# A change to a kernel

A Trainium2 kernel in Tile for eight cores. Each change is traced through the code before it is run; then its result is given, and at the end why.

## The inputs

From the reference program:

~~~python
kernel_name = 'mk_xattn_ffn_d1_seqx_r4_bb3742'
~~~

The reference program's inputs, by name, type and shape, before any split over the cores:

~~~text
x: bfloat16 [4, 512, 512]
ctx_512: bfloat16 [4, 512, 128]
L0_xattn_W0: bfloat16 [8, 128, 64]
L0_xattn_a_self0: bfloat16 [8, 64]
L0_xattn_a_neigh0: bfloat16 [8, 64]
L0_xattn_b0: bfloat16 [8, 64]
L0_xattn_W1: bfloat16 [8, 512, 64]
L0_xattn_a_self1: bfloat16 [8, 64]
L0_xattn_a_neigh1: bfloat16 [8, 64]
L0_xattn_b1: bfloat16 [8, 64]
L0_ffn_gate_w: bfloat16 [16, 512]
L0_ffn_expert_up_w: bfloat16 [16, 704, 512]
L0_ffn_expert_down_w: bfloat16 [16, 512, 352]
L0_ffn_shared_up_w: bfloat16 [1408, 512]
L0_ffn_shared_down_w: bfloat16 [512, 704]
~~~

## The kernel

This version passes the check below. Parts that the changes do not touch are left out, as marked.

~~~python
import concourse.bass as bass
import concourse.tile as tile
from concourse import mybir
from concourse.masks import make_identity
from contextlib import ExitStack
from concourse.libnrt import PhysicalAddress, get_dma_mask_from_physical, logical_to_physical_core_id
F32 = mybir.dt.float32
BF = mybir.dt.bfloat16
I32 = mybir.dt.int32
U32 = mybir.dt.uint32
ACT = mybir.ActivationFunctionType
ALU = mybir.AluOpType
AX = mybir.AxisListType
GROUPS = [4, 4, 4, 2, 1, 1]
def input_shard_spec():
    return {
        "x": (("core_a", "core_b"), None, None),
        "ctx_512": (("core_a", "core_b"), None, None),
    }
def kernel(tc, ins, outs):
    nc = tc.nc
    x = ins["x"]
    ctx = ins["ctx_512"]
    out = outs[0]
    V = nc.vector
    S = nc.scalar
    T = nc.tensor
    with ExitStack() as es:
# ... lines 29 to 32 left out
        acc = [psA.tile([128, 512], F32, name=f"acc{t}") for t in range(2)]
        U = [psA.tile([128, 2, 256], F32, name=f"U{c}") for c in range(3)]
        M = [psA.tile([128, 512], F32, name=f"M{k}") for k in range(3)]
        gbanks = [u[:].rearrange("p a b -> p (a b)") for u in U] + [m[:] for m in M]
        gcount = [0]
        def gbank():
            gcount[0] += 1
            return gbanks[(gcount[0] - 1) % 6]
        ges = ExitStack()
        gpool = ges.enter_context(tc.sbuf_pool(name="gat", bufs=1))
        tpool = ges.enter_context(tc.sbuf_pool(name="tmp", bufs=2))
        xt = gpool.tile([128, 4, 512], BF, name="xt")
        for t in range(4):
            nc.scalar.dma_start(out=xt[:, t, :], in_=x[0, t * 128:(t + 1) * 128, :])
        ctxn = gpool.tile([128, 4, 128], BF, name="ctxn")
        nc.sync.dma_start(out=ctxn[:], in_=ctx[0].rearrange("(c p) f -> p c f", p=128))
        w0 = gpool.tile([128, 8, 64], BF, name="w0")
        nc.sync.dma_start(out=w0[:], in_=ins["L0_xattn_W0"].rearrange("h f o -> f h o"))
        bb = gpool.tile([1, 2, 512], BF, name="bb")
        nc.sync.dma_start(out=bb[:, 0], in_=ins["L0_xattn_b0"].rearrange("h o -> (h o)").unsqueeze(0))
        nc.sync.dma_start(out=bb[:, 1], in_=ins["L0_xattn_b1"].rearrange("h o -> (h o)").unsqueeze(0))
        gwn = gpool.tile([16, 512], BF, name="gwn")
        nc.sync.dma_start(out=gwn[:], in_=ins["L0_ffn_gate_w"][:, :])
        w1 = gpool.tile([128, 8, 4, 64], BF, name="w1")
        nc.sync.dma_start(out=w1[:], in_=ins["L0_xattn_W1"].rearrange("h (p c) o -> p h c o", c=4))
        av = gpool.tile([8, 2, 2, 64], BF, name="av")
        for l in range(2):
            for k, nm in enumerate(("self", "neigh")):
                nc.scalar.dma_start(out=av[:, l, k, :], in_=ins[f"L0_xattn_a_{nm}{l}"][:, :])
        pid = nc.sync.partition_id()
        offs = (pid % 2) * 256
        xo = ppool.tile([128, 2, 512], BF, name="xo")
        nc.sync.dma_start(out=xo[:], in_=x[0, bass.ds(offs, 256), :].rearrange("(t p) d -> p t d", p=128))
        offpe = (nc.tensor.partition_id() % 2) * 256
        su = wpool.tile([128, 4, 1408], BF, name="su")
        sd = wpool.tile([128, 6, 512], BF, name="sd")
        nc.sync.dma_start_transpose(out=su[:], in_=ins["L0_ffn_shared_up_w"][:, :])
        for i in range(2):
            nc.sync.dma_start_transpose(out=sd[:, 3 * i:3 * i + 2, :], in_=ins["L0_ffn_shared_down_w"][:, 352 * i:352 * i + 256])
            nc.sync.dma_start_transpose(out=sd[:, 3 * i + 2:3 * i + 3, :], in_=ins["L0_ffn_shared_down_w"][:, 352 * i + 224:352 * i + 352])
        eus, eds, where = [], [], []
        uw, dw = ins["L0_ffn_expert_up_w"], ins["L0_ffn_expert_down_w"]
        def load_group(pool, gi):
            e0 = sum(GROUPS[:gi])
            k = GROUPS[gi]
            eu = pool.tile([128, 4, k * 704], BF, name=f"eu{gi}")
            ed = pool.tile([128, 3, k * 512], BF, name=f"ed{gi}")
            nc.sync.dma_start_transpose(out=eu[:], in_=uw[e0:e0 + k].rearrange("e h d -> (e h) d"))
            dv = dw[e0:e0 + k].rearrange("e d h -> (e d) h")
            nc.sync.dma_start_transpose(out=ed[:, 0:2, :], in_=dv[:, 0:256])
            nc.sync.dma_start_transpose(out=ed[:, 2:3, :], in_=dv[:, 224:352])
            eus.append(eu)
            eds.append(ed)
            where.extend((gi, j) for j in range(k))
        for gi in range(2):
            load_group(wpool, gi)
        zz = cpool.tile([128, 512], BF, name="zz")
        nc.gpsimd.memset(zz[:], 0.0)
        ident = cpool.tile([128, 128], BF, name="ident")
        make_identity(nc, ident[:])
        ones = cpool.tile([128, 128], BF, name="ones")
        nc.gpsimd.memset(ones[:], 1.0)
        onesf = cpool.tile([1, 128], F32, name="onesf")
        nc.gpsimd.memset(onesf[:], 1.0)
        identf = cpool.tile([128, 128], F32, name="identf")
        nc.gpsimd.tensor_copy(identf[:], ident[:])
        triu = cpool.tile([128, 128], BF, name="triu")
        nc.gpsimd.affine_select(out=triu[:], in_=ones[:], pattern=[[1, 128]], compare_op=ALU.is_gt,
                                fill=0.0, base=0, channel_multiplier=-1)
        iota1 = cpool.tile([128, 256], BF, name="iota1")
        nc.gpsimd.iota(iota1[:], [[1, 256]], base=1, channel_multiplier=0, allow_small_or_imprecise_dtypes=True)
        iota16 = cpool.tile([128, 16], F32, name="iota16")
        nc.gpsimd.iota(iota16[:], [[1, 16]], base=0, channel_multiplier=0, allow_small_or_imprecise_dtypes=True)
        m32 = cpool.tile([128, 1], F32, name="m32")
        nc.gpsimd.memset(m32[:], 1.0)
        nc.gpsimd.memset(m32[0:32], 0.0)
        low = cpool.tile([128, 4, 4], F32, name="low")
# ... lines 110 to 112 left out
        y = ppool.tile([128, 2, 512], F32, name="y")
        xn = ppool.tile([128, 2, 512], BF, name="xn")
        xnT = ppool.tile([128, 4, 256], BF, name="xnT")
        posm = ppool.tile([128, 2, 16], F32, name="posm")
        cw = ppool.tile([128, 2, 16], F32, name="cw")
        ci = ppool.tile([1, 2, 16], I32, name="ci")
        sgu = [ppool.tile([128, 3, 2, 256], BF, name=f"sgu{k}") for k in range(2)]
        xgs = [ppool.tile([128, 4, 256], BF, name=f"xg{k}") for k in range(2)]
        Ps = [ppool.tile([128, 2, 256], BF, name=f"P{k}") for k in range(2)]
        yys = [ppool.tile([128, 2, 512], BF, name=f"yy{k}") for k in range(2)]
# ... lines 123 to 127 left out
        oh = gpool.tile([128, 4, 512], BF, name="oh")
        ohT = gpool.tile([128, 4, 512], BF, name="ohT")
        zT = gpool.tile([128, 512], BF, name="zT")
        h = gpool.tile([128, 4, 4, 128], BF, name="h")
        gT = gpool.tile([128, 4, 256], BF, name="gT")
        gw = gpool.tile([128, 4, 16], F32, name="gw")
        gwb = gpool.tile([128, 4, 16], BF, name="gwb")
        csb = gpool.tile([128, 16], F32, name="csb")
        junk = gpool.tile([128, 512], BF, name="junk")
        xm4 = gpool.tile([128, 4], F32, name="xm4")
        xs2 = gpool.tile([128, 4], F32, name="xs2")
        ssq = gpool.tile([128, 2, 4], F32, name="ssq")
        viol = gpool.tile([128, 2], F32, name="viol")
        flag = gpool.tile([1, 1], I32, name="flag")
        def warm(n):
            for _ in range(n):
                T.matmul(acc[1][:], lhsT=zz[:, 0:128], rhs=zz[:], start=True, stop=True)
        def elu_act(ps):
            r = tpool.tile([128, 512], F32, name="elu_r")
            S.activation(out=r[:], in_=ps, func=ACT.Relu, scale=-1.0)
            S.activation(out=r[:], in_=r[:], func=ACT.Exp, scale=-1.0)
            return r
        ms_ = tc.manual_schedule(engines={mybir.EngineType.PE, mybir.EngineType.Activation, mybir.EngineType.DVE, mybir.EngineType.Pool})
        es.enter_context(ms_)
        dgs, zps, hps, rel = {}, {}, {}, {}
        def stA(t):
            mx = tpool.tile([128, 8], F32, name="mx")
            V.max(out=mx[:], in_=xt[:, t, :])
            nc.gpsimd.tensor_copy(xm4[:, t:t + 1], mx[:, 0:1])
            cnt = tpool.tile([128, 1], F32, name="cnt")
            V.tensor_scalar(out=oh[:, t, :], in0=xt[:, t, :], scalar1=mx[:, 0:1], scalar2=0.0,
                            op0=ALU.is_equal, op1=ALU.add, accum_out=cnt[:])
            rc = tpool.tile([128, 1], F32, name="rc")
            V.reciprocal(rc[:], cnt[:])
            dg = tpool.tile([128, 128], BF, name="dg")
            V.tensor_scalar(out=dg[:], in0=ident[:], scalar1=rc[:], scalar2=None, op0=ALU.mult)
            dgs[t] = dg
        def stB(t):
            b = gbank()
            for c in range(4):
                T.matmul(b[:, c * 128:(c + 1) * 128], lhsT=oh[:, t, c * 128:(c + 1) * 128], rhs=dgs[t][:], start=True, stop=True)
            S.copy(ohT[:, :, t * 128:(t + 1) * 128], b.rearrange("p (a b) -> p a b", a=4))
        def stC(t):
            b = gbank()
            for c in range(4):
                T.matmul(b[:, 0:128], lhsT=ctxn[:, c, :], rhs=ohT[:, c, t * 128:(t + 1) * 128], start=(c == 0), stop=(c == 3))
            V.tensor_copy(zT[:, t * 128:(t + 1) * 128], b[:, 0:128])
        def stD(t):
            b = gbank()
            T.matmul(b, lhsT=ones[0:1, :], rhs=bb[:, 0], start=True, stop=False)
            T.matmul(b, lhsT=zT[:, t * 128:(t + 1) * 128], rhs=w0[:].rearrange("p h o -> p (h o)"), start=False, stop=True)
            rel[t] = (elu_act(b), b)
        def stE(t):
            r, b = rel[t]
            V.scalar_tensor_tensor(out=h[:, t].rearrange("q c p -> q p c"), in0=r[:].rearrange("q (p c) -> q p c", c=4),
                                   scalar=-1.0, in1=b.rearrange("q (p c) -> q p c", c=4), op0=ALU.add, op1=ALU.max)
        for t in range(4):
            S.activation(out=junk[:], in_=xt[:, t, :], func=ACT.Square, accum_out=xs2[:, t:t + 1])
        warm(14)
        stA(0)
        stB(0)
        stA(1)
        warm(1)
        stC(0)
        stB(1)
        stD(0)
        stA(2)
        stC(1)
        stB(2)
        stD(1)
        stE(0)
        stA(3)
        stC(2)
        stB(3)
        stD(2)
        stE(1)
        stC(3)
        b = gbank()
        for c in range(4):
            T.matmul(b[:, c * 16:(c + 1) * 16], lhsT=gwn[:, c * 128:(c + 1) * 128], rhs=ident[:16, :16], start=True, stop=True)
        stD(3)
        stE(2)
        S.copy(gw[:].rearrange("p a b -> p (a b)"), b[:, 0:64])
        S.copy(gwb[:].rearrange("p a b -> p (a b)"), b[:, 0:64])
        wsq = gpool.tile([128, 8, 4, 64], BF, name="wsq")
        w0sq = gpool.tile([128, 512], BF, name="w0sq")
        asq = gpool.tile([8, 2, 128], F32, name="asq")
        an2 = gpool.tile([8, 2], F32, name="an2")
        wn2 = gpool.tile([1, 2, 8], F32, name="wn2")
        kk = gpool.tile([1, 2], F32, name="kk")
        kb = gpool.tile([128, 2], F32, name="kb")
        S.activation(out=wsq[:].rearrange("p h c o -> p (h c o)"), in_=w1[:].rearrange("p h c o -> p (h c o)"), func=ACT.Square)
        S.activation(out=w0sq[:], in_=w0[:].rearrange("p h o -> p (h o)"), func=ACT.Square)
        S.activation(out=asq[:].rearrange("p l f -> p (l f)"), in_=av[:].rearrange("p l k o -> p (l k o)"), func=ACT.Square)
        for c in range(4):
            S.activation(out=junk[:, 0:128], in_=ctxn[:, c, :], func=ACT.Square, accum_out=ssq[:, 0, c:c + 1])
        bw = [gbank(), gbank()]
        def norms():
            T.matmul(bw[0][0:1, :], lhsT=ones[:, 0:1], rhs=w0sq[:], start=True, stop=True)
            for c in range(4):
                T.matmul(bw[1][0:1, :].rearrange("p (h o) -> p h o", o=64), lhsT=ones[:, 0:1], rhs=wsq[:, :, c, :], start=(c == 0), stop=(c == 3))
            for l in range(2):
                V.tensor_reduce(out=wn2[:, l], in_=bw[l][0:1, :].rearrange("p (h o) -> p h o", o=64), axis=AX.X, op=ALU.add)
            V.tensor_reduce(out=an2[:], in_=asq[:], axis=AX.X, op=ALU.add)
        def check1():
            b = gbank()
            for l in range(2):
                T.matmul(b[0:1, 8 * l:8 * l + 8], lhsT=an2[:, l:l + 1], rhs=identf[0:8, 0:8], start=True, stop=True)
            V.tensor_tensor(out=wn2[:].rearrange("p l h -> p (l h)"), in0=wn2[:].rearrange("p l h -> p (l h)"), in1=b[0:1, 0:16], op=ALU.mult)
            V.tensor_reduce(out=kk[:], in_=wn2[:], axis=AX.X, op=ALU.max)
            return b
        def check1b(b):
            T.matmul(b[:, 16:18], lhsT=onesf[:], rhs=kk[:], start=True, stop=True)
            V.tensor_copy(kb[:], b[:, 16:18])
        def check2():
            bnd = tpool.tile([128, 2, 4], F32, name="bnd")
            V.tensor_tensor(out=bnd[:], in0=ssq[:], in1=kb[:].unsqueeze(2).to_broadcast([128, 2, 4]), op=ALU.mult)
            yield
            V.tensor_tensor(out=cl[:], in0=cl[:], in1=cr[:], op=ALU.is_lt)
            yield
            V.tensor_reduce(out=viol[:, 1:2], in_=bnd[:].rearrange("p l t -> p (l t)"), axis=AX.X, op=ALU.max)
            yield
            V.tensor_reduce(out=viol[:, 0:1], in_=cl[:].rearrange("p k t -> p (k t)"), axis=AX.X, op=ALU.add)
            yield
            V.tensor_scalar(out=viol[:, 1:2], in0=viol[:, 1:2], scalar1=117000.0, scalar2=viol[:, 0:1], op0=ALU.is_gt, op1=ALU.add)
            b = gbank()
            T.matmul(b[0:1, 32:33], lhsT=viol[:, 1:2], rhs=onesc[:], start=True, stop=True)
            yield
            yield
            yield
            V.tensor_scalar(out=flag[:], in0=b[0:1, 32:33], scalar1=0.0, scalar2=None, op0=ALU.add)
        onesc = gpool.tile([128, 1], F32, name="onesc")
        G = nc.gpsimd
        G.memset(onesc[:], 1.0)
        p1 = gpool.tile([128, 4], F32, name="p1")
        p2 = gpool.tile([128, 4], F32, name="p2")
        cl = gpool.tile([128, 2, 4], F32, name="cl")
        cr = gpool.tile([128, 2, 4], F32, name="cr")
        half_ = gpool.tile([128, 4, 256], F32, name="half_")
# ... lines 267 to 272 left out
        G.tensor_scalar(out=p1[:], in0=xs1, scalar1=1.0 / 512, scalar2=None, op0=ALU.mult)
        G.tensor_tensor(out=p2[:], in0=xm4[:], in1=p1[:], op=ALU.subtract)
        G.tensor_tensor(out=p1[:], in0=p1[:], in1=p1[:], op=ALU.mult)
        G.tensor_scalar(out=xs2[:], in0=xs2[:], scalar1=1.0001 / 512, scalar2=None, op0=ALU.mult)
        G.tensor_tensor(out=p1[:], in0=xs2[:], in1=p1[:], op=ALU.subtract)
        G.tensor_scalar(out=cr[:, 0], in0=p1[:], scalar1=3.7, scalar2=3.7e-5, op0=ALU.mult, op1=ALU.add)
        G.tensor_tensor(out=cl[:, 0], in0=p2[:], in1=p2[:], op=ALU.mult)
        G.tensor_tensor(out=cl[:, 1], in0=xm4[:], in1=xm4[:], op=ALU.mult)
        G.tensor_scalar(out=cr[:, 1], in0=cl[:, 0], scalar1=2.0 ** -14, scalar2=None, op0=ALU.mult)
        gp = [gbank(), gbank()]
        for c in range(4):
            if c == 3:
                stE(3)
            for f in range(4):
                T.matmul(gp[f // 2][:, (f % 2) * 256:(f % 2 + 1) * 256], lhsT=h[:, c, f, :], rhs=ohT[:, c, bass.ds(offpe, 256)],
                         start=(c == 0 and f % 2 == 0), stop=(c == 3), skip_group_check=True)
        for f in range(2):
            (S.copy if f else V.tensor_copy)(gT[:, 2 * f:2 * f + 2, :].rearrange("p a b -> p (a b)"), gp[f])
        b = gbank()
        for c in range(4):
            T.matmul(b[:, 0:16], lhsT=ones[:], rhs=gwb[:, c, :], start=(c == 0), stop=(c == 3))
        S.copy(csb[:], b[:, 0:16])
        for c in range(4):
            S.activation(out=junk[:].rearrange("q (c p) -> q c p", c=4), in_=h[:, c], func=ACT.Square, accum_out=ssq[:, 1, c:c + 1])
        norms()
        bk = check1()
        ops_ = [gbank(), gbank()]
        for t in range(2):
            T.matmul(ops_[t], lhsT=ones[0:1, :], rhs=bb[:, 1], start=True, stop=False)
        mv = tpool.tile([128, 2, 2], F32, name="mv")
        ve = tpool.tile([128, 2], F32, name="ve")
        rs = tpool.tile([128, 2], F32, name="rs")
        sh = tpool.tile([128, 2], I32, name="sh")
        q = tpool.tile([128, 2], F32, name="q")
        u = tpool.tile([128, 2, 2], F32, name="u")
        nmean = tpool.tile([128, 2], F32, name="nmean")
        nb = tpool.tile([128, 2], F32, name="nb")
        v = tpool.tile([128, 2, 16], F32, name="v")
        rb = gbank()
        raws = [rb[:, 0:16], rb[:, 16:32]]
        yTs = []
        def l1a(t):
            for f in range(4):
                T.matmul(ops_[t].rearrange("q (h o) -> q h o", o=64), lhsT=gT[:, f, t * 128:(t + 1) * 128], rhs=w1[:, :, f, :], start=False, stop=(f == 3))
            r = elu_act(ops_[t])
            e1 = tpool.tile([128, 512], F32, name="e1")
            V.scalar_tensor_tensor(out=e1[:], in0=r[:], scalar=-1.0, in1=ops_[t], op0=ALU.add, op1=ALU.max)
            V.tensor_tensor(out=y[:, t, :], in0=e1[:], in1=xo[:, t, :], op=ALU.add)
            st = tpool.tile([128, 6], F32, name="st")
            V.bn_stats(out=st[:], in_=y[:, t, :])
            V.bn_aggr(out=mv[:, t], in_=st[:])
        def l1b(t):
            yp = gbank()
            for c in range(4):
                T.transpose(yp[:, c * 128:(c + 1) * 128], y[:, t, c * 128:(c + 1) * 128], identf[:])
            yT = tpool.tile([128, 4, 128], F32, name="yT")
            S.copy(yT[:].rearrange("p a b -> p (a b)"), yp)
            yTs.append(yT)
        def l1c(t):
            raw = raws[t]
            for c in range(4):
                T.matmul(raw, lhsT=yTs[t][:, c, :], rhs=gw[:, c, :], start=(c == 0), stop=(c == 3))
        l1a(0)
        check1b(bk)
        l1a(1)
        warm(2)
        l1b(0)
        warm(6)
        l1b(1)
        l1c(0)
        warm(3)
        l1c(1)
        def newton(fill):
            V.tensor_scalar(out=nmean[:], in0=mv[:, :, 0], scalar1=-1.0, scalar2=None, op0=ALU.mult)
            next(fill, None)
            V.tensor_scalar(out=ve[:], in0=mv[:, :, 1], scalar1=1e-5, scalar2=None, op0=ALU.add)
            next(fill, None)
            V.tensor_scalar(out=sh[:], in0=ve[:].bitcast(I32), scalar1=1, scalar2=None, op0=ALU.logical_shift_right)
            next(fill, None)
            V.tensor_scalar(out=rs[:].bitcast(I32), in0=sh[:], scalar1=-1.0, scalar2=float(0x5f3759df), op0=ALU.mult, op1=ALU.add)
            next(fill, None)
            V.tensor_tensor(out=q[:], in0=rs[:], in1=rs[:], op=ALU.mult)
            next(fill, None)
            V.tensor_tensor(out=q[:], in0=q[:], in1=ve[:], op=ALU.mult)
            next(fill, None)
            V.scalar_tensor_tensor(out=u[:, :, 0], in0=q[:], scalar=3.0, in1=rs[:], op0=ALU.subtract, op1=ALU.mult)
            next(fill, None)
            V.tensor_tensor(out=q[:], in0=u[:, :, 0], in1=u[:, :, 0], op=ALU.mult)
            next(fill, None)
            V.tensor_tensor(out=q[:], in0=q[:], in1=ve[:], op=ALU.mult)
            next(fill, None)
            V.scalar_tensor_tensor(out=u[:, :, 1], in0=q[:], scalar=12.0, in1=u[:, :, 0], op0=ALU.subtract, op1=ALU.mult)
            next(fill, None)
            V.tensor_scalar(out=rs[:], in0=u[:, :, 1], scalar1=0.0625, scalar2=None, op0=ALU.mult)
            next(fill, None)
            V.tensor_tensor(out=nb[:], in0=nmean[:], in1=rs[:], op=ALU.mult)
            next(fill, None)
            for _ in fill:
                pass
        def post(raws):
            for t in range(2):
                V.scalar_tensor_tensor(out=v[:, t], in0=csb[:], scalar=nmean[:, t:t + 1], in1=raws[t], op0=ALU.mult, op1=ALU.add)
            S.activation(out=xn[:, 0, :], in_=y[:, 0, :], func=ACT.Identity, scale=rs[:, 0:1], bias=nb[:, 0:1])
            V.tensor_scalar(out=xn[:, 1, :], in0=y[:, 1, :], scalar1=rs[:, 1:2], scalar2=nb[:, 1:2], op0=ALU.mult, op1=ALU.add)
            warm(3)
            for t in range(2):
                b = gbank()
                for c in range(4):
                    T.matmul(b[:, c * 128:(c + 1) * 128], lhsT=xn[:, t, c * 128:(c + 1) * 128], rhs=ident[:], start=True, stop=True)
                S.copy(xnT[:, :, t * 128:(t + 1) * 128], b.rearrange("p (a b) -> p a b", a=4))
            gs = tpool.tile([128, 2, 4], F32, name="gs")
            V.tensor_reduce(out=gs[:], in_=v[:].rearrange("p t (g k) -> p t g k", g=4), axis=AX.X, op=ALU.max)
            ga = gs[:].unsqueeze(2).to_broadcast([128, 2, 4, 4])
            gb = gs[:].unsqueeze(3).to_broadcast([128, 2, 4, 4])
            g1 = tpool.tile([128, 2, 4, 4], F32, name="g1")
            g2 = tpool.tile([128, 2, 4, 4], F32, name="g2")
            vm = tpool.tile([128, 2], F32, name="vm")
            nm = tpool.tile([128, 2], F32, name="nm")
            V.tensor_tensor(out=g2[:], in0=ga, in1=gb, op=ALU.is_ge)
            V.tensor_tensor(out=g1[:], in0=ga, in1=gb, op=ALU.is_gt)
            V.tensor_reduce(out=vm[:], in_=gs[:], axis=AX.X, op=ALU.max)
            V.tensor_tensor(out=g2[:], in0=g2[:], in1=low[:].unsqueeze(1).to_broadcast([128, 2, 4, 4]), op=ALU.mult)
            V.scalar_tensor_tensor(out=nm[:], in0=vm[:], scalar=-1.0, in1=rs[:], op0=ALU.mult, op1=ALU.mult)
            V.tensor_tensor(out=g1[:], in0=g1[:], in1=g2[:], op=ALU.max)
            rank = tpool.tile([128, 8], F32, name="rank")
            V.tensor_reduce(out=rank[:], in_=g1[:].rearrange("p t g k -> p (t g) k"), axis=AX.X, op=ALU.add)
            V.tensor_scalar(out=rank[:], in0=rank[:], scalar1=2.0, scalar2=-1e30, op0=ALU.is_ge, op1=ALU.mult)
            ms = tpool.tile([128, 2, 16], F32, name="ms")
            V.tensor_tensor(out=ms[:].rearrange("p t (g k) -> p (t g) k", g=4), in0=rank[:].unsqueeze(2).to_broadcast([128, 8, 4]),
                            in1=v[:].rearrange("p t (g k) -> p (t g) k", g=4), op=ALU.add)
            em = tpool.tile([128, 2, 8], F32, name="em")
            ei = tpool.tile([128, 2, 8], U32, name="ei")
# ... lines 405 to 408 left out
            eif = tpool.tile([128, 2, 4], F32, name="eif")
            V.tensor_copy(eif[:], ei[:, :, 0:4])
            ohe = tpool.tile([128, 2, 4, 16], F32, name="ohe")
            V.tensor_tensor(out=ohe[:].rearrange("p t k e -> p (t k) e"), in0=iota16[:].unsqueeze(1).to_broadcast([128, 8, 16]),
                            in1=eif[:].rearrange("p t k -> p (t k)").unsqueeze(2).to_broadcast([128, 8, 16]), op=ALU.is_equal)
            mask = tpool.tile([128, 2, 16], BF, name="mask")
            with nc.allow_low_precision("0/1 values"):
                V.tensor_reduce(out=mask[:], in_=ohe[:].rearrange("p t k e -> p t e k"), axis=AX.X, op=ALU.add)
            s = tpool.tile([128, 2, 16], F32, name="s")
            Z = tpool.tile([128, 2], F32, name="Z")
            for t in range(2):
                S.activation(out=s[:, t], in_=v[:, t], func=ACT.Exp, scale=rs[:, t:t + 1], bias=nm[:, t:t + 1], accum_out=Z[:, t:t + 1])
            pos = M[2][:, 0:32].rearrange("p (t e) -> p t e", t=2)
            ncp = M[1][0:1, 0:16]
            def slots():
                T.matmul(pos[:, 0, :], lhsT=triu[:], rhs=mask[:, 0], start=True, stop=True)
                T.matmul(pos[:, 1, :], lhsT=ones[:], rhs=mask[:, 0], start=True, stop=False)
                T.matmul(pos[:, 1, :], lhsT=triu[:], rhs=mask[:, 1], start=False, stop=True)
                for t in range(2):
                    T.matmul(ncp, lhsT=ones[:, 0:1], rhs=mask[:, t], start=(t == 0), stop=(t == 1))
                V.scalar_tensor_tensor(out=posm[:], in0=pos, scalar=1.0, in1=mask[:], op0=ALU.add, op1=ALU.mult)
                c2 = tpool.tile([1, 16], F32, name="c2")
                V.tensor_scalar(out=ci[:, 0], in0=ncp, scalar1=1.0, scalar2=None, op0=ALU.max)
                V.tensor_scalar(out=c2[:], in0=ncp, scalar1=128.0, scalar2=511.0, op0=ALU.is_gt, op1=ALU.mult)
                V.tensor_scalar(out=ci[:, 1], in0=c2[:], scalar1=1.0, scalar2=None, op0=ALU.add)
                wsum = tpool.tile([128, 2], F32, name="wsum")
                V.tensor_tensor(out=cw[:], in0=s[:], in1=mask[:], op=ALU.mult)
                V.tensor_reduce(out=wsum[:], in_=cw[:], axis=AX.X, op=ALU.add)
                V.scalar_tensor_tensor(out=wsum[:], in0=Z[:], scalar=1e-20, in1=wsum[:], op0=ALU.mult, op1=ALU.add)
                V.reciprocal(wsum[:], wsum[:])
                V.tensor_tensor(out=cw[:], in0=cw[:], in1=wsum[:].unsqueeze(2).to_broadcast([128, 2, 16]), op=ALU.mult)
            warm(4)
            slots()
        newton(check2())
        def slow():
            with tc.sbuf_pool(name="slow", bufs=1) as sp:
                eps = sp.tile([128, 1], F32, name="eps")
                V.memset(eps[:], 1e-5)
                Mb = sp.tile([128, 512], F32, name="Mb")
                ee = sp.tile([128, 512], F32, name="ee")
                e2 = sp.tile([128, 512], F32, name="e2")
                al = sp.tile([128, 512], BF, name="al")
                alT = sp.tile([128, 4, 128], BF, name="alT")
                aB = sp.tile([128, 2, 512], BF, name="aB")
                at = sp.tile([128, 2, 4, 8], F32, name="at")
                atT = sp.tile([8, 512], F32, name="atT")
                srow = sp.tile([8, 8, 128], F32, name="srow")
                V.memset(srow[:], 1.0)
                nc.gpsimd.affine_select(out=srow[:], in_=srow[:], pattern=[[-1, 8], [0, 128]], compare_op=ALU.is_equal,
                                        fill=0.0, base=0, channel_multiplier=1)
                st = sp.tile([128, 6], F32, name="st_s")
                ms4 = sp.tile([128, 4, 2], F32, name="ms4")
                small = sp.tile([128, 4], F32, name="small")
                r1 = sp.tile([128, 64], F32, name="r1")
                small8 = sp.tile([128, 8], F32, name="small8")
                mst = sp.tile([128, 2], F32, name="mst")
                sr1 = sp.tile([8, 128], F32, name="sr1")
# ... lines 466 to 473 left out
                for l in range(2):
# ... lines 475 to 493 left out
                    with tc.For_i(0, 4) as t:
# ... lines 495 to 498 left out
                        with tc.For_i(0, 8) as hd:
# ... lines 500 to 510 left out
                            for c in range(4):
                                T.matmul(pb[:, c * 128:(c + 1) * 128], lhsT=al[:, c * 128:(c + 1) * 128], rhs=ident[:], start=True, stop=True)
                            V.tensor_copy(alT[:].rearrange("p a b -> p (a b)"), pb)
                            po = pc[:, 0:64]
                            T.matmul(po, lhsT=ones[0:1, :], rhs=bb[:, l, bass.ds(hd * 64, 64)], start=True, stop=False)
                            for c in range(4):
                                T.matmul(po, lhsT=alT[:, c, :], rhs=feat[:, c, bass.ds(hd * 64, 64)], start=False, stop=(c == 3))
                            S.activation(out=r1[:], in_=po, func=ACT.Relu, scale=-1.0)
                            S.activation(out=r1[:], in_=r1[:], func=ACT.Exp, scale=-1.0)
                            if l == 0:
                                V.scalar_tensor_tensor(out=h[:, bass.ds(t, 1), :, bass.ds(hd * 16, 16)].rearrange("q a c p -> q (a p) c"),
                                                       in0=r1[:].rearrange("q (p c) -> q p c", c=4), scalar=-1.0,
                                                       in1=po.rearrange("q (p c) -> q p c", c=4), op0=ALU.add, op1=ALU.max)
                            else:
                                V.scalar_tensor_tensor(out=hv[:, bass.ds(t, 1), bass.ds(hd * 64, 64)].rearrange("q a f -> q (a f)"),
                                                       in0=r1[:], scalar=-1.0, in1=po, op0=ALU.add, op1=ALU.max)
                offv = (nc.vector.partition_id() % 2) * 2
                for t in range(2):
                    V.tensor_tensor(out=y[:, t, :].unsqueeze(1), in0=hv[:, bass.ds(offv + t, 1), :], in1=xo[:, t, :].unsqueeze(1), op=ALU.add)
                    V.bn_stats(out=st[:], in_=y[:, t, :])
                    V.bn_aggr(out=mv[:, t], in_=st[:])
                    yp = (pa, pb)[t]
                    for c in range(4):
                        T.transpose(yp[:, c * 128:(c + 1) * 128], y[:, t, c * 128:(c + 1) * 128], identf[:])
                    S.copy(yTs[t][:].rearrange("p a b -> p (a b)"), yp)
                for t in range(2):
                    l1c(t)
                newton(iter(()))
        fl = nc.values_load(flag[0:1, 0:1], engines=[mybir.EngineType.PE, mybir.EngineType.Activation, mybir.EngineType.DVE, mybir.EngineType.Pool, mybir.EngineType.SP],
                            skip_runtime_bounds_check_because="compared with zero only")
        with tc.If(fl > 0):
            slow()
        post(raws)
        ges.close()
        wpool2 = es.enter_context(tc.sbuf_pool(name="wts2", bufs=1, reuse_waits="tile"))
        for gi in range(2, len(GROUPS)):
# ... lines 547 to 549 left out
        def bank():
            mi[0] += 1
            return M[mi[0] % 3]
        OC = [0, 128, 224]
        def glu(c, a, par, rA=None):
            sg, uc = sgu[par][:, c, 0, :], sgu[par][:, c, 1, :]
            fa = (lambda ap: ap.shape_from_register(rA)) if rA is not None else (lambda ap: ap)
            S.activation(out=fa(sg), in_=fa(U[c][:, 0, :]), func=ACT.Silu)
            if c == 2:
                S.activation(out=fa(uc), in_=fa(U[c][:, 1, :]), func=ACT.Copy, scale=m32[:])
            else:
                S.activation(out=fa(uc), in_=fa(U[c][:, 1, :]), func=ACT.Copy)
            V.tensor_tensor(out=a[:, c], in0=sg, in1=uc, op=ALU.mult)
        def sup(i):
            a = fp.tile([128, 3, 256], BF, name="a")
            for c in range(3):
                for gu in range(2):
                    r0 = 352 * i + OC[c] + 704 * gu
                    for d in range(4):
                        T.matmul(U[c][:, gu, :], lhsT=su[:, d, r0:r0 + 128], rhs=xnT[:, d, :], start=(d == 0), stop=(d == 3))
                glu(c, a, i)
            return a
        def sdown(i, a):
            for t in range(2):
                for c in range(3):
                    T.matmul(acc[t][:], lhsT=a[:, c, t * 128:(t + 1) * 128], rhs=sd[:, 3 * i + c, :],
                             start=(i == 0 and c == 0), stop=False, skip_group_check=True)
        def reg(eng, which, e, idx):
            hi = 512 if which else 256
            _, (r,) = nc.values_load_multi_w_load_instructions(
                ci[0:1, which, e:e + 1], engines=[eng.engine], min_val=1, max_val=hi,
                skip_runtime_bounds_check_because="counts of 256 tokens, clamped to at least 1 where they are made")
            sr = eng.shape_register(idx)
            eng.move_shape([sr], [[(1, r)]])
            return sr
        def prep(e):
            n_pe = reg(T, 0, e, 2 * e)
            n_dve = reg(V, 0, e, e)
            P = Ps[e % 2]
            dgw = fp.tile([128, 2, 128], BF, name="dgw")
            for t in range(2):
                nc.gpsimd.tensor_scalar(out=dgw[:, t, :], in0=ident[:], scalar1=cw[:, t, e:e + 1], scalar2=None, op0=ALU.mult)
                V.tensor_scalar(out=P[:, t, :], in0=iota1[:], scalar1=posm[:, t, e:e + 1], scalar2=None, op0=ALU.is_equal)
            return n_pe, n_dve, dgw
        def gather(e, pr):
# ... lines 595 to 609 left out
            PT = fp.tile([128, 2, 256], BF, name="PT", bufs=3)
            V.tensor_copy(PT[:].rearrange("p a b -> p (a b)"), b[:])
            return PT
        def eup(e, pr):
# ... lines 614 to 618 left out
            a = fp.tile([128, 3, 256], BF, name="a")
# ... lines 620 to 642 left out
        def scat(e, m_pe, PT):
            yy = yys[e % 2]
            for t in range(2):
                T.matmul(acc[t][:], lhsT=PT[:, 0, t * 128:(t + 1) * 128], rhs=yy[:, 0], start=False, stop=False, skip_group_check=True)
                T.matmul(acc[t][:].shape_from_register(m_pe), lhsT=PT[:, 1, t * 128:(t + 1) * 128],
                         rhs=yy[:, 1].shape_from_register(m_pe), start=False, stop=(e == 15), skip_group_check=True)
# ... lines 649 to 652 left out
        PT = gather(0, pr)
# ... lines 654 to 656 left out
        for e in range(16):
# ... lines 658 to 665 left out
            PT = nPT
        scat(*late)
        mine = fp.tile([128, 2, 512], BF, name="mine", bufs=1)
# ... lines 669 to 690 left out
~~~

## The check

Each version is built for the chip and then run in the instruction-level simulator with its race detector on. The run must end, and the outputs must be finite and agree with the reference within bounds. A version can fail by a data race, a semaphore race, a deadlock, NaN or inf, wrong values, a read of memory that it has not written, or a refusal by the build. The simulator fills memory that was never written with NaN and refuses most reads of bytes that still belong to an earlier tile. Tile gives a tile its slot at its first write; tiles of one tag take their slots in the order in which the code first writes them, while other ready work may be reordered; a deadlock over slots is found when the kernel is built.

## Change 1, to the kernel above

~~~diff
--- before.py
+++ after.py
@@ -58,7 +58,7 @@
         av = gpool.tile([8, 2, 2, 64], BF, name="av")
         for l in range(2):
             for k, nm in enumerate(("self", "neigh")):
-                nc.scalar.dma_start(out=av[:, l, k, :], in_=ins[f"L0_xattn_a_{nm}{l}"][:, :])
+                nc.sync.dma_start(out=av[:, l, k, :], in_=ins[f"L0_xattn_a_{nm}{l}"][:, :])
         pid = nc.sync.partition_id()
         offs = (pid % 2) * 256
         xo = ppool.tile([128, 2, 512], BF, name="xo")
@@ -133,6 +133,13 @@
         gw = gpool.tile([128, 4, 16], F32, name="gw")
         gwb = gpool.tile([128, 4, 16], BF, name="gwb")
         csb = gpool.tile([128, 16], F32, name="csb")
+        wsq = gpool.tile([128, 8, 4, 64], BF, name="wsq")
+        w0sq = gpool.tile([128, 512], BF, name="w0sq")
+        asq = gpool.tile([8, 2, 128], F32, name="asq")
+        an2 = gpool.tile([8, 2], F32, name="an2")
+        wn2 = gpool.tile([1, 2, 8], F32, name="wn2")
+        kk = gpool.tile([1, 2], F32, name="kk")
+        kb = gpool.tile([128, 2], F32, name="kb")
         junk = gpool.tile([128, 512], BF, name="junk")
         xm4 = gpool.tile([128, 4], F32, name="xm4")
         xs2 = gpool.tile([128, 4], F32, name="xs2")
@@ -149,6 +156,13 @@
             return r
         ms_ = tc.manual_schedule(engines={mybir.EngineType.PE, mybir.EngineType.Activation, mybir.EngineType.DVE, mybir.EngineType.Pool})
         es.enter_context(ms_)
+        OC = [0, 128, 224]
+        def sup_mm(i, cs):
+            for c in cs:
+                for gu in range(2):
+                    r0 = 352 * i + OC[c] + 704 * gu
+                    for d in range(4):
+                        T.matmul(U[c][:, gu, :], lhsT=su[:, d, r0:r0 + 128], rhs=xnT[:, d, :], start=(d == 0), stop=(d == 3))
         dgs, zps, hps, rel = {}, {}, {}, {}
         def stA(t):
             mx = tpool.tile([128, 8], F32, name="mx")
@@ -181,54 +195,58 @@
             r, b = rel[t]
             V.scalar_tensor_tensor(out=h[:, t].rearrange("q c p -> q p c"), in0=r[:].rearrange("q (p c) -> q p c", c=4),
                                    scalar=-1.0, in1=b.rearrange("q (p c) -> q p c", c=4), op0=ALU.add, op1=ALU.max)
-        for t in range(4):
+        def sqx(t):
             S.activation(out=junk[:], in_=xt[:, t, :], func=ACT.Square, accum_out=xs2[:, t:t + 1])
+        def sqh(c):
+            S.activation(out=junk[:].rearrange("q (c p) -> q c p", c=4), in_=h[:, c], func=ACT.Square, accum_out=ssq[:, 1, c:c + 1])
+        for c in range(4):
+            S.activation(out=junk[:, 0:128], in_=ctxn[:, c, :], func=ACT.Square, accum_out=ssq[:, 0, c:c + 1])
+        sqx(0)
         warm(14)
         stA(0)
         stB(0)
         stA(1)
+        warm(3)
+        stC(0)
         warm(1)
-        stC(0)
         stB(1)
         stD(0)
+        warm(1)
         stA(2)
         stC(1)
+        warm(1)
         stB(2)
         stD(1)
         stE(0)
         stA(3)
+        warm(1)
         stC(2)
+        warm(1)
         stB(3)
         stD(2)
+        sqx(1)
         stE(1)
+        V.tensor_tensor(out=w0sq[:], in0=w0[:].rearrange("p h o -> p (h o)"), in1=w0[:].rearrange("p h o -> p (h o)"), op=ALU.mult)
+        warm(1)
         stC(3)
         b = gbank()
         for c in range(4):
             T.matmul(b[:, c * 16:(c + 1) * 16], lhsT=gwn[:, c * 128:(c + 1) * 128], rhs=ident[:16, :16], start=True, stop=True)
         stD(3)
         stE(2)
+        S.activation(out=asq[:].rearrange("p l f -> p (l f)"), in_=av[:].rearrange("p l k o -> p (l k o)"), func=ACT.Square)
         S.copy(gw[:].rearrange("p a b -> p (a b)"), b[:, 0:64])
         S.copy(gwb[:].rearrange("p a b -> p (a b)"), b[:, 0:64])
-        wsq = gpool.tile([128, 8, 4, 64], BF, name="wsq")
-        w0sq = gpool.tile([128, 512], BF, name="w0sq")
-        asq = gpool.tile([8, 2, 128], F32, name="asq")
-        an2 = gpool.tile([8, 2], F32, name="an2")
-        wn2 = gpool.tile([1, 2, 8], F32, name="wn2")
-        kk = gpool.tile([1, 2], F32, name="kk")
-        kb = gpool.tile([128, 2], F32, name="kb")
-        S.activation(out=wsq[:].rearrange("p h c o -> p (h c o)"), in_=w1[:].rearrange("p h c o -> p (h c o)"), func=ACT.Square)
-        S.activation(out=w0sq[:], in_=w0[:].rearrange("p h o -> p (h o)"), func=ACT.Square)
-        S.activation(out=asq[:].rearrange("p l f -> p (l f)"), in_=av[:].rearrange("p l k o -> p (l k o)"), func=ACT.Square)
-        for c in range(4):
-            S.activation(out=junk[:, 0:128], in_=ctxn[:, c, :], func=ACT.Square, accum_out=ssq[:, 0, c:c + 1])
+        V.tensor_tensor(out=wsq[:].rearrange("p h c o -> p (h c o)"), in0=w1[:].rearrange("p h c o -> p (h c o)"), in1=w1[:].rearrange("p h c o -> p (h c o)"), op=ALU.mult)
         bw = [gbank(), gbank()]
         def norms():
             T.matmul(bw[0][0:1, :], lhsT=ones[:, 0:1], rhs=w0sq[:], start=True, stop=True)
             for c in range(4):
                 T.matmul(bw[1][0:1, :].rearrange("p (h o) -> p h o", o=64), lhsT=ones[:, 0:1], rhs=wsq[:, :, c, :], start=(c == 0), stop=(c == 3))
+        def norms_v():
+            V.tensor_reduce(out=an2[:], in_=asq[:], axis=AX.X, op=ALU.add)
             for l in range(2):
                 V.tensor_reduce(out=wn2[:, l], in_=bw[l][0:1, :].rearrange("p (h o) -> p h o", o=64), axis=AX.X, op=ALU.add)
-            V.tensor_reduce(out=an2[:], in_=asq[:], axis=AX.X, op=ALU.add)
         def check1():
             b = gbank()
             for l in range(2):
@@ -250,12 +268,9 @@
             V.tensor_reduce(out=viol[:, 0:1], in_=cl[:].rearrange("p k t -> p (k t)"), axis=AX.X, op=ALU.add)
             yield
             V.tensor_scalar(out=viol[:, 1:2], in0=viol[:, 1:2], scalar1=117000.0, scalar2=viol[:, 0:1], op0=ALU.is_gt, op1=ALU.add)
-            b = gbank()
-            T.matmul(b[0:1, 32:33], lhsT=viol[:, 1:2], rhs=onesc[:], start=True, stop=True)
-            yield
-            yield
-            yield
-            V.tensor_scalar(out=flag[:], in0=b[0:1, 32:33], scalar1=0.0, scalar2=None, op0=ALU.add)
+            T.matmul(rb[0:1, 64:65], lhsT=viol[:, 1:2], rhs=onesc[:], start=True, stop=True)
+        def check3():
+            V.tensor_scalar(out=flag[:], in0=rb[0:1, 64:65], scalar1=0.0, scalar2=None, op0=ALU.add)
         onesc = gpool.tile([128, 1], F32, name="onesc")
         G = nc.gpsimd
         G.memset(onesc[:], 1.0)
@@ -282,24 +297,29 @@
         gp = [gbank(), gbank()]
         for c in range(4):
             if c == 3:
+                norms()
                 stE(3)
             for f in range(4):
                 T.matmul(gp[f // 2][:, (f % 2) * 256:(f % 2 + 1) * 256], lhsT=h[:, c, f, :], rhs=ohT[:, c, bass.ds(offpe, 256)],
                          start=(c == 0 and f % 2 == 0), stop=(c == 3), skip_group_check=True)
+            if c < 2:
+                sqh(c)
         for f in range(2):
             (S.copy if f else V.tensor_copy)(gT[:, 2 * f:2 * f + 2, :].rearrange("p a b -> p (a b)"), gp[f])
         b = gbank()
         for c in range(4):
             T.matmul(b[:, 0:16], lhsT=ones[:], rhs=gwb[:, c, :], start=(c == 0), stop=(c == 3))
         S.copy(csb[:], b[:, 0:16])
-        for c in range(4):
-            S.activation(out=junk[:].rearrange("q (c p) -> q c p", c=4), in_=h[:, c], func=ACT.Square, accum_out=ssq[:, 1, c:c + 1])
-        norms()
-        bk = check1()
+        sqh(2)
+        sqh(3)
+        sqx(2)
+        sqx(3)
+        norms_v()
         ops_ = [gbank(), gbank()]
         for t in range(2):
             T.matmul(ops_[t], lhsT=ones[0:1, :], rhs=bb[:, 1], start=True, stop=False)
-        mv = tpool.tile([128, 2, 2], F32, name="mv")
+        var2 = tpool.tile([128, 2], F32, name="var2")
+        s1 = tpool.tile([128, 2], F32, name="s1")
         ve = tpool.tile([128, 2], F32, name="ve")
         rs = tpool.tile([128, 2], F32, name="rs")
         sh = tpool.tile([128, 2], I32, name="sh")
@@ -317,10 +337,10 @@
             r = elu_act(ops_[t])
             e1 = tpool.tile([128, 512], F32, name="e1")
             V.scalar_tensor_tensor(out=e1[:], in0=r[:], scalar=-1.0, in1=ops_[t], op0=ALU.add, op1=ALU.max)
-            V.tensor_tensor(out=y[:, t, :], in0=e1[:], in1=xo[:, t, :], op=ALU.add)
-            st = tpool.tile([128, 6], F32, name="st")
-            V.bn_stats(out=st[:], in_=y[:, t, :])
-            V.bn_aggr(out=mv[:, t], in_=st[:])
+            V.scalar_tensor_tensor(out=y[:, t, :], in0=e1[:], scalar=1.0, in1=xo[:, t, :], op0=ALU.mult, op1=ALU.add, accum_out=s1[:, t:t + 1])
+            V.tensor_scalar(out=nmean[:, t:t + 1], in0=s1[:, t:t + 1], scalar1=-1.0 / 512, scalar2=None, op0=ALU.mult)
+        def sqy(t):
+            S.activation(out=junk[:], in_=y[:, t, :], func=ACT.Square, bias=nmean[:, t:t + 1], accum_out=var2[:, t:t + 1])
         def l1b(t):
             yp = gbank()
             for c in range(4):
@@ -333,19 +353,18 @@
             for c in range(4):
                 T.matmul(raw, lhsT=yTs[t][:, c, :], rhs=gw[:, c, :], start=(c == 0), stop=(c == 3))
         l1a(0)
+        bk = check1()
+        l1a(1)
         check1b(bk)
-        l1a(1)
+        sqy(0)
+        warm(1)
+        l1b(0)
         warm(2)
-        l1b(0)
-        warm(6)
+        sqy(1)
         l1b(1)
         l1c(0)
-        warm(3)
-        l1c(1)
         def newton(fill):
-            V.tensor_scalar(out=nmean[:], in0=mv[:, :, 0], scalar1=-1.0, scalar2=None, op0=ALU.mult)
-            next(fill, None)
-            V.tensor_scalar(out=ve[:], in0=mv[:, :, 1], scalar1=1e-5, scalar2=None, op0=ALU.add)
+            V.tensor_scalar(out=ve[:], in0=var2[:], scalar1=1.0 / 512, scalar2=1e-5, op0=ALU.mult, op1=ALU.add)
             next(fill, None)
             V.tensor_scalar(out=sh[:], in0=ve[:].bitcast(I32), scalar1=1, scalar2=None, op0=ALU.logical_shift_right)
             next(fill, None)
@@ -369,7 +388,7 @@
             next(fill, None)
             for _ in fill:
                 pass
-        def post(raws):
+        def post(raws, mid):
             for t in range(2):
                 V.scalar_tensor_tensor(out=v[:, t], in0=csb[:], scalar=nmean[:, t:t + 1], in1=raws[t], op0=ALU.mult, op1=ALU.add)
             S.activation(out=xn[:, 0, :], in_=y[:, 0, :], func=ACT.Identity, scale=rs[:, 0:1], bias=nb[:, 0:1])
@@ -437,9 +456,11 @@
                 V.scalar_tensor_tensor(out=wsum[:], in0=Z[:], scalar=1e-20, in1=wsum[:], op0=ALU.mult, op1=ALU.add)
                 V.reciprocal(wsum[:], wsum[:])
                 V.tensor_tensor(out=cw[:], in0=cw[:], in1=wsum[:].unsqueeze(2).to_broadcast([128, 2, 16]), op=ALU.mult)
-            warm(4)
+            mid()
             slots()
         newton(check2())
+        l1c(1)
+        check3()
         def slow():
             with tc.sbuf_pool(name="slow", bufs=1) as sp:
                 eps = sp.tile([128, 1], F32, name="eps")
@@ -528,7 +549,9 @@
                 for t in range(2):
                     V.tensor_tensor(out=y[:, t, :].unsqueeze(1), in0=hv[:, bass.ds(offv + t, 1), :], in1=xo[:, t, :].unsqueeze(1), op=ALU.add)
                     V.bn_stats(out=st[:], in_=y[:, t, :])
-                    V.bn_aggr(out=mv[:, t], in_=st[:])
+                    V.bn_aggr(out=mst[:], in_=st[:])
+                    V.tensor_scalar(out=nmean[:, t:t + 1], in0=mst[:, 0:1], scalar1=-1.0, scalar2=None, op0=ALU.mult)
+                    V.tensor_scalar(out=var2[:, t:t + 1], in0=mst[:, 1:2], scalar1=512.0, scalar2=None, op0=ALU.mult)
                     yp = (pa, pb)[t]
                     for c in range(4):
                         T.transpose(yp[:, c * 128:(c + 1) * 128], y[:, t, c * 128:(c + 1) * 128], identf[:])
@@ -540,7 +563,7 @@
                             skip_runtime_bounds_check_because="compared with zero only")
         with tc.If(fl > 0):
             slow()
-        post(raws)
+        post(raws, lambda: sup_mm(0, (0, 1)))
         ges.close()
         wpool2 = es.enter_context(tc.sbuf_pool(name="wts2", bufs=1, reuse_waits="tile"))
         for gi in range(2, len(GROUPS)):
@@ -550,7 +573,6 @@
         def bank():
             mi[0] += 1
             return M[mi[0] % 3]
-        OC = [0, 128, 224]
         def glu(c, a, par, rA=None):
             sg, uc = sgu[par][:, c, 0, :], sgu[par][:, c, 1, :]
             fa = (lambda ap: ap.shape_from_register(rA)) if rA is not None else (lambda ap: ap)
@@ -563,10 +585,8 @@
         def sup(i):
             a = fp.tile([128, 3, 256], BF, name="a")
             for c in range(3):
-                for gu in range(2):
-                    r0 = 352 * i + OC[c] + 704 * gu
-                    for d in range(4):
-                        T.matmul(U[c][:, gu, :], lhsT=su[:, d, r0:r0 + 128], rhs=xnT[:, d, :], start=(d == 0), stop=(d == 3))
+                if i > 0 or c == 2:
+                    sup_mm(i, (c,))
                 glu(c, a, i)
             return a
         def sdown(i, a):
~~~

### Trace

**Step 1. The diff in order.**
- `av` loads move from `nc.scalar` to `nc.sync`.
- `wsq`, `w0sq`, `asq`, `an2`, `wn2`, `kk`, `kb` are allocated earlier in `gpool`, with the same names and shapes.
- `OC` and a new `sup_mm(i, cs)` are defined early; it writes `U[c]` from `su` and `xnT`.
- The loop over `t` that squared `xt` becomes `sqx(t)`, writing `xs2[:, t:t+1]`; `sqh(c)` writes `ssq[:, 1, c]`; the `ctxn` squares move ahead. `sqx(0)` is called before `warm(14)` and `sqx(1)` after `stD(2)`. More `warm` calls go onto `acc[1]`.
- `w0sq` and `wsq` move from ScalarE to VectorE; `norms` is split into `norms` and `norms_v`.
- `check2` loses its `gbank()` and uses `rb[0:1, 64:65]`; `check3` writes `flag`.
- `norms()`, `sqh(0..3)`, `sqx(2)`, `sqx(3)` and `norms_v()` are placed around the `gp` loop; `check1` moves after `l1a(0)`.
- `mv` is replaced by `s1`, `nmean` and `var2`, with `sqy` on ScalarE; `slow` follows suit through `mst`.
- `l1c(1)` and `check3()` follow `newton`; `post` takes `mid`, which issues `sup_mm(0, (0, 1))`; `sup` skips those two chunks for `i == 0`.

**Step 2. `av` and the moved tiles.** `av` has the same destination and the same later reader, the `asq` activation. The moved tiles are each written before use: `asq` after `stE(2)`, `w0sq` after `stE(1)`, `wsq` after the gate copies. `norms()` comes later, at `c == 3`. The products `w0 * w0` and `w1 * w1` have SBUF inputs that both start at partition 0, so the quadrant hazard for two SBUF inputs does not arise.

**Step 3. Bank rotation.** The printed `gbank` calls run: `stB(0)` U0, `stC(0)` U1, `stB(1)` U2, `stD(0)` M0, `stC(1)` M1, `stB(2)` M2, `stD(1)` U0, `stC(2)` U1, `stB(3)` U2, `stD(2)` M0, `stC(3)` M1, gate M2, `stD(3)` U0, `bw` U1 and U2. Taking no call in the left-out lines 267 to 272, `gp` gets M0 and M1, the `csb` sum M2, `ops_` U0 and U1, `rb` U2, `check1` M0, and `l1b` M1 and M2.

`ops_[0]` on U0 follows `stE(3)`, the last reader of that bank. `ops_[1]` on U1 and `rb` on U2 follow the reads of `bw` in `norms_v()`. These are tile accesses that Tile orders.

**Step 4. Do the groups inside `rb` damage each other?** `l1c(0)` fills columns 0:16 and closes with `stop=(c == 3)`. Then the `viol` matmul writes column 64, and then `l1c(1)` writes 16:32. The Trainium skill's PSUM page says that a `first_mm` matmul clears written-bits over the bank but leaves the data. The three groups run one after another, never interleaved, so no partial sum is lost.

**Step 5. Who writes `xs2`, and before which read?** The tile is `xs2 = gpool.tile([128, 4], F32, name="xs2")`. Its printed producer is `sqx(t)`, one column per call:
- `sqx(0)` is before `warm(14)` and writes column 0.
- `sqx(1)` is after `stD(2)` and writes column 1.
- `sqx(2)` and `sqx(3)` come after `S.copy(csb[:], b[:, 0:16])`, which is after the `gp` loop.

The reader is `G.tensor_scalar(out=xs2[:], in0=xs2[:], scalar1=1.0001 / 512, ...)`, which takes all four columns. It stands before `gp = [gbank(), gbank()]`. Did the diff move it? The hunk that edits `check2` ends at old line 261 and the next starts at old line 282, with `gp`. Their offsets agree: the earlier hunk goes 250 to 268 and shrinks by three lines, and 282 + 15 = 297. Nothing between was altered, so the Pool block keeps its place.

**Step 6. Can scheduling rescue this order?** Dependencies are recorded as the code is traced. When the Pool read of columns 2 and 3 is traced, `sqx(2)` has not been traced, so no edge from that write to this read can exist. The later write in `sqx(2)` instead becomes a write after a read and must wait for the Pool instruction. Pool and ScalarE are also both listed in `manual_schedule`. Hence columns 2 and 3 are read before any `sqx` has written them.

Could something else have filled them? `junk`, `xm4` and `ssq` are separate tiles. `stA` writes `xm4`, not `xs2`. Lines 267 to 272 lead up to `xs1`; what they write is left out. The previous code filled `xs2` wholly by its four activations, so an extra initialiser there would have had no purpose. On the printed lines, 2 × 128 floats have no writer before the read.

**Step 7. What follows from those columns.** The read yields NaN. `p1 = xs2 - p1` makes `p1[:, 2:4]` NaN and `cr[:, 0, 2:4]` NaN. In `check2`, `is_lt` against NaN could well give 0, and `flag` could stay 0, so the outputs might be finite. The later `sqx(2)` and `sqx(3)` values are never consumed. The unwritten read itself is still a failure under the check, whatever the outputs.

**Step 8. Statistics.** `s1` is the row sum of `y`, `nmean = -s1/512`, and `sqy` sums `(y + nmean)^2` into `var2`. `ve = var2/512 + 1e-5` matches the old variance. `slow` writes `var2 = 512 * var` and `nmean`, so `newton(iter(()))` agrees there. `ssq[:, 1]` is full before `check2` reads it, since `sqh(0..3)` all precede `l1a(0)`.

**Step 9. `post` and `sup`.** `mid()` writes U0 and U1 after the two `xnT` copies have read their banks. `raws` on U2 are consumed at the head of `post`, and U2 gets its first `sup_mm` later. `slots` uses M1 and M2. The calls around `sup(0)` and the banks of `slow` are partly left out, and no conclusion is drawn from them.

**Step 10. Forecast.** The fault in steps 5 and 6 holds on every schedule: Pool scales all of `xs2` while columns 2 and 3 have no earlier write. It also comes early, before `l1a`. The same fact could be reported as NaN on the way, but the first event is the read of unwritten bytes. No other fault was found in the printed lines. The version is expected to fail by a read of memory that was never written.

Verdict before the run: it reads memory that it has not written, or goes out of bounds (chance of passing: 4 in 100).

### Result

The version read memory that it had not written, or went out of bounds.

~~~text
concourse.bass_interp.WorkerFailure: Worker process crashed during simulation: 1 (exit code 1), 2 (exit code 1), 3 (exit code 1), 4 (exit code 1), 5 (exit code 1), 6 (exit code 1), 7 (exit code 1), 8 (exit code 1)
Worker 1 raised RuntimeError: Attempt to read data for sbuf tensor xs2_228 (id: 61) accessed memory that's partially uninitialized
(The other workers' errors are in this exception's `raised`, and on stderr.)
~~~

## Trying a fix

Steps 5 and 6 found it: the message's xs2_228 (id: 61) is `xs2`, partially uninitialized because `sqx(2)` and `sqx(3)` follow the Pool scaling. All eight workers crash. The repair moves that scaling and its two dependents behind `sqx(3)`, keeping the change's later squares.

~~~diff
--- before.py
+++ after.py
@@ -289,7 +289,4 @@
         G.tensor_tensor(out=p2[:], in0=xm4[:], in1=p1[:], op=ALU.subtract)
         G.tensor_tensor(out=p1[:], in0=p1[:], in1=p1[:], op=ALU.mult)
-        G.tensor_scalar(out=xs2[:], in0=xs2[:], scalar1=1.0001 / 512, scalar2=None, op0=ALU.mult)
-        G.tensor_tensor(out=p1[:], in0=xs2[:], in1=p1[:], op=ALU.subtract)
-        G.tensor_scalar(out=cr[:, 0], in0=p1[:], scalar1=3.7, scalar2=3.7e-5, op0=ALU.mult, op1=ALU.add)
         G.tensor_tensor(out=cl[:, 0], in0=p2[:], in1=p2[:], op=ALU.mult)
         G.tensor_tensor(out=cl[:, 1], in0=xm4[:], in1=xm4[:], op=ALU.mult)
@@ -315,4 +312,7 @@
         sqx(2)
         sqx(3)
+        G.tensor_scalar(out=xs2[:], in0=xs2[:], scalar1=1.0001 / 512, scalar2=None, op0=ALU.mult)
+        G.tensor_tensor(out=p1[:], in0=xs2[:], in1=p1[:], op=ALU.subtract)
+        G.tensor_scalar(out=cr[:, 0], in0=p1[:], scalar1=3.7, scalar2=3.7e-5, op0=ALU.mult, op1=ALU.add)
         norms_v()
         ops_ = [gbank(), gbank()]
~~~

All four columns of `xs2` are now written before Pool scales them, and `p1` still holds the squared mean. `cr[:, 0]` is filled before `check2` reads it, and no tile is added. Pool now waits for late ScalarE squares, but those need nothing from Pool's moved lines, so no cycle arises. The remaining risk is a second fault in the shifted banks or the left-out lines of `slow` and `gather`. Chance of passing: 85 in 100.

The patched version passed the check.

The pass confirms that moving the three Pool lines behind `sqx(3)` is enough; the patched version was not run on a chip. The patch cures the fault, and the late squares of the change stay. It gives up the chance that the scaling and its two dependents run before the `gp` loop. Calling `sqx(2)` and `sqx(3)` before the Pool block would also put every writer before the read, but it would take back the later place that the change gave to those squares; that version was not run. The pass does not show whether `slow()` ran.

## Why change 1 failed

Tile orders a write before a read only when the write is traced first, as step 6 says. Before the change, one loop ran all four Square activations ahead of `warm(14)`, so every column had its writer before the Pool block, wherever that block stood later.

A chip would be harmed too (not run). Nothing shown says that the read would raise an error there, and leftover bytes would enter `cr[:, 0]`, so the test that sets `flag` and selects `slow()` would use garbage for two of four token groups. Outputs might still agree.

The trace in hindsight. Step 5 decided it by listing the writers of each `xs2` column against the unmoved Pool line, and step 6 showed that a later traced write gives this read no edge. Recounted, the hunk offsets of step 5 (18, less three lines, gives 15, and 282 + 15 = 297), the bank rotation of step 3 and the 2 × 128 floats of step 6 hold.

Step 3 assumed no bank call in the left-out lines. Step 6 argued, from the old activations, that those lines hold no initialiser; the message settles that doubt. Step 7 said flatly that the read yields NaN; the simulator refused the read itself, so NaN in `cr` and `flag` staying at 0 were never run. The trace named no second fault, and the pass of the patched version, which keeps the rest of the change, agrees with that.

To carry over. When a loop that fills a tile column by column is split and some calls move later, find every reader of the moved columns, on any engine and including unchanged lines, and check that it still stands after the writer of each column that it reads.
